# Macaron transformer block: ternary feed-forward, causal multi-head attention, second feed-forward

A Trainium2 kernel in raw Bass, and a series of changes to it. Each change is traced through the code, then its result is given.

The kernel runs four batches through half a ternary feed-forward layer, causal attention with 16 heads, and another half feed-forward layer. `HEAD` prepares batch 0. Each `BODY` pass then runs the 48 attention steps of one batch and overlaps its ending with the front of the next, and `TAIL` finishes the last batch. Projections, transposes, row maxima and residual products are "uses" of four ring banks in PSUM, counted by `ring_full` and `ring_free`, while scores and accumulators have their own banks. Queries and keys are split into high and low parts, written to DRAM scratch and read back stacked into `qst` and `kst`. Every order between engines and DMAs comes from hand-written semaphore counts, and those on uses are derived from `SLOTS` and `filler`.

## The inputs

The reference program's inputs, by name, type and shape:

~~~text
L0_attn_x: float32 [4, 1024, 512]
L0_attn_Wqkv: float32 [512, 1536]
L0_attn_bqkv: float32 [1536]
L0_attn_Wo: float32 [512, 512]
L0_attn_bo: float32 [512]
L0_ffn_weight: float32 [512, 512]
L0_ffn_bias: float32 [512]
~~~

## The kernel

This version passes the check below.

~~~python
from contextlib import ExitStack
import concourse.bass as bass
from concourse import mybir
F32 = mybir.dt.float32
F32R = mybir.dt.float32r
BF16 = mybir.dt.bfloat16
ALU = mybir.AluOpType
ACT = mybir.ActivationFunctionType
AX = mybir.AxisListType.X
P = 128
B, S, D = 4, 1024, 512
HEADS, HD = 16, 32
TILES = S // P
KC = D // P
GROUPS = HEADS // 4
CW = 512
CHUNKS = S // CW
QPC = CW // P
SCALE = float(HD) ** -0.5
EPS_LN = 1e-5
EPS_FFN = 1e-10
NEG = -1e30
KQ = 3 * HD
HI, LO = 0, 1
K_, Q_ = 0, 1
W_COLUMN = {K_: D, Q_: 0}
RING = 4
STEPS = QPC + 2 * QPC
def step_of(i):
    c, kb = (0, i) if i < QPC else (1, i - QPC)
    return c, kb, max(0, P * kb - CW * c)
def diagonal(i):
    c, kb, _ = step_of(i)
    return kb >= QPC * c
def maxima(g, c):
    return [("A", g, h, QPC * c + r, kc) for h in range(4) for r in range(QPC) for kc in range(c + 1)]
def pieces(g):
    return [("P", g, K_, 0), ("P", g, Q_, 0), ("P", g, K_, 1), ("P", g, Q_, 1)]
AHEAD = 24
AHEAD_0 = 24
def share(work, n, i):
    part = work[len(work) * i // n:len(work) * (i + 1) // n]
    return part[:(len(part) + 1) // 2], part[(len(part) + 1) // 2:]
def filler(g, i):
    first, second = [], []
    if i < 2:
        first, second = share(maxima(g, 1)[AHEAD if g else AHEAD_0:], 2, i)
    elif i == 2:
        first = [("M", g, 1)]
    if g + 1 == GROUPS:
        if i >= STEPS - FIRST_SLOT:
            return SLOTS[i - STEPS + FIRST_SLOT], []
        return first, second
    if i < 4:
        return first + second, [pieces(g + 1)[i]]
    first, second = share(maxima(g + 1, 0) + maxima(g + 1, 1)[:AHEAD], STEPS - 4, i - 4)
    return first, second + ([("M", g + 1, 0)] if i == 8 else [])
def norm_parts(g, i):
    if i <= QPC:
        return 2 * g - 1, [i - 1] if g and i else []
    per = 2 if g + 1 == GROUPS else 1
    return 2 * g, [n for n in range(per * (i - QPC - 1), per * (i - QPC)) if n < 4]
def between():
    a, a1 = maxima(0, 0), maxima(0, 1)
    p = pieces(0)
    return [
        [("O", 0)],
        [("O", 1)],
        [("O", 2), ("T3", 0)],
        [("F2", 0), ("O", 3), ("T3", 1)],
        [("F2", 1), ("T3", 2)],
        [("F2", 2), ("T3", 3)],
        [("F2", 3), ("O", 4), ("T1", 0)],
        [("O", 5), ("F1", 0), ("T1", 1)],
        [("O", 6), ("F1", 1), ("T3", 4), ("T1", 2)],
        [("F2", 4), ("O", 7), ("F1", 2), ("T3", 5), ("T1", 3), ("T2", 0)],
        [("F2", 5), ("F1", 3), ("T3", 6), ("T2", 1)],
        [("F2", 6), ("T3", 7), ("T2", 2), ("V", 0)],
        [("F2", 7), ("T1", 4), ("T2", 3), ("V", 1)],
        [("F1", 4), ("T1", 5), p[0]],
        [("F1", 5), ("T1", 6), ("V", 2), p[1]],
        [("F1", 6), ("T1", 7), ("T2", 4), ("V", 3)],
        [("F1", 7), ("T2", 5), ("V", 4)],
        [("T2", 6), a[0], a[1], ("V", 5), a[2], a[3]],
        [("T2", 7), a[4], a[5], a[6], a[7]],
        [a[8], p[2], a[9], a[10], a[11]],
        [a[12], p[3], a[13], a[14], a[15]],
        [("M", 0, 0), ("V", 6)],
        [("V", 7)] + a1[:8],
        a1[8:AHEAD_0],
    ]
SLOTS = between()
FIRST_SLOT = 4
ENDING = ("O", "T3", "F2")
class Order:
    def __init__(self, uses, slots, before, split_before):
        self.slots, self.before, self.split_before = slots, before, split_before
        self.uses = uses
        self.at = {u: n for n, u in enumerate(uses)}
        self.split = {u: n for n, u in enumerate([u for u in uses if u[0] in ("T1", "T2", "T3", "P", "M")])}
        assert len(self.at) == len(uses)
def flat(slots):
    return [u for s in slots for u in s]
SETUP_USES = 6
GROUP_USES = [u for g in range(GROUPS) for i in range(STEPS) for part in filler(g, i) for u in part]
HEAD = Order(flat([[u for u in s if u[0] not in ENDING] for s in SLOTS[FIRST_SLOT:]]),
             [[u for u in s if u[0] not in ENDING] for s in SLOTS], SETUP_USES, 0)
_BASE, _SPLIT = SETUP_USES + len(HEAD.uses), len(HEAD.split)
BODY = Order(GROUP_USES + flat(SLOTS[FIRST_SLOT:]), SLOTS, _BASE, _SPLIT)
TAIL = Order(GROUP_USES + flat([[u for u in s if u[0] in ENDING] for s in SLOTS[FIRST_SLOT:]]),
             [[u for u in s if u[0] in ENDING] for s in SLOTS], _BASE, _SPLIT)
R, NSPLIT = len(BODY.uses), len(BODY.split)
assert R % RING == 0
NEXT_W = [("WV", k) for k in range(KC)] + [("QK", g, j) for g in (0, 1) for j in (K_, Q_)]
WCHUNKS = [("QK", g, j) for g in (2, 3) for j in (K_, Q_)] + [("WO", g) for g in range(KC)] + NEXT_W
W, FIRST_W = len(WCHUNKS), len(NEXT_W)
WAT = {w: FIRST_W + n for n, w in enumerate(WCHUNKS)}
SPLIT_SLOTS = {4: NEXT_W[0], 5: NEXT_W[1], 6: NEXT_W[2], 7: NEXT_W[3], 8: NEXT_W[4], 9: NEXT_W[5],
               20: NEXT_W[6], 21: NEXT_W[7]}
SPLIT_STEPS = {(0, 4): WCHUNKS[0], (0, 5): WCHUNKS[1], (1, 4): WCHUNKS[2], (1, 5): WCHUNKS[3],
               (3, 4): WCHUNKS[4], (3, 5): WCHUNKS[5], (3, 6): WCHUNKS[6], (3, 7): WCHUNKS[7]}
LOAD_STEPS = {(0, 1): WCHUNKS[0], (0, 2): WCHUNKS[1], (1, 1): WCHUNKS[2], (1, 2): WCHUNKS[3],
              (2, 1): WCHUNKS[4], (2, 2): WCHUNKS[5], (3, 5): WCHUNKS[6], (3, 6): WCHUNKS[7]}
NS = 4 * STEPS * GROUPS
NSTEP = STEPS * GROUPS
NDIAG = 2 * QPC * GROUPS
NCH = CHUNKS * GROUPS
def macaron_kernel(nc, x, wqkv, bqkv, wo, bo, wf, bf, out):
    with ExitStack() as ctx:
        def sb(name, shape, dt=F32):
            return ctx.enter_context(nc.sbuf_tensor(name, shape, dt))
        def sem(name):
            return ctx.enter_context(nc.semaphore(name))
        xt = sb("xt", [P, TILES, D])
        wfT = sb("wfT", [P, KC, D], F32R)
        wqk = sb("wqk", [P, 2, 2, KC, P], F32R)
        stage = sb("stage", [P, 2, D])
        hT = sb("hT", [P, 2, KC, S], F32R)
        hts = sb("hts", [P, 2, 2, KC, P], F32R)
        hn = sb("hn", [P, 3, D])
        v = sb("v", [P, TILES, D])
        nat = sb("nat", [P, 2, 2, CW], F32R)
        kst = [sb(f"kst{n}", [P, CHUNKS, 4, CW], F32R) for n in range(2)]
        qst = [sb(f"qst{n}", [P, CHUNKS, 4, CW], F32R) for n in range(2)]
        prob = sb("prob", [P, 2, 4, CW])
        o32 = sb("o32", [P, 4, CW])
        rec = sb("rec", [P, CW])
        junk = sb("junk", [P, 2, CW], BF16)
        mask = sb("mask", [P, CW], BF16)
        ident = sb("ident", [P, P])
        ones = sb("ones", [P, P])
        hb = sb("hb", [P, D])
        bo2 = sb("bo2", [P, D])
        bqk = sb("bqk", [P, 3 * KC])
        small = sb("small", [P, 8])
        st6 = sb("st6", [P, 3, 2, 6])
        mv = sb("mv", [P, 3, TILES, 2])
        ve = sb("ve", [P, 3, TILES])
        rstd = sb("rstd", [P, 3, TILES])
        nmr = sb("nmr", [P, 3, TILES])
        mst = sb("mst", [P, 3, 4 * QPC])
        mcol = sb("mcol", [P, 4 * QPC])
        mrow = sb("mrow", [4 * QPC, 2, 2, P], F32R)
        scr = nc.dram_tensor("stack_scratch", [2, CHUNKS, 2, HD, 4, CW], F32, kind="Internal").ap()
        wvT, woT = qst[1], qst[0]
        bank = [ctx.enter_context(nc.psum_tensor(f"bank{n}", [P, CW], F32)) for n in range(8)]
        sbank, accv, accs = bank[4:6], bank[6], bank[7]
        ring_full, ring_free = sem("ring_full"), sem("ring_free")
        hi_done = sem("hi_done")
        s_full, s_exp = sem("s_full"), sem("s_exp")
        masked, step_used = sem("masked"), sem("step_used")
        acc_free = sem("acc_free")
        rec_done, norm_done = sem("rec_done"), sem("norm_done")
        o_hi, o_split = sem("o_hi"), sem("o_split")
        w_hi, w_split = sem("w_hi"), sem("w_split")
        st_done = [sem(f"st_done{n}") for n in range(3)]
        mv_done = [sem(f"mv_done{n}") for n in range(3)]
        ve_done = [sem(f"ve_done{n}") for n in range(3)]
        rs_done = [sem(f"rs_done{n}") for n in range(3)]
        nm_done = [sem(f"nm_done{n}") for n in range(3)]
        hn_done = [sem(f"hn_done{n}") for n in range(3)]
        xb_done = [sem(f"xb_done{n}") for n in range(3)]
        mcol_done = sem("mcol_done")
        x_in = [sem(f"x_in{t}") for t in range(TILES)]
        x_out = [sem(f"x_out{t}") for t in range(TILES)]
        staged = [sem(f"staged{n}") for n in range(2)]
        scr_in = sem("scr_in")
        stk_in = [[sem(f"stk_in{j}{c}") for c in range(CHUNKS)] for j in range(2)]
        mrow_in = [sem(f"mrow_in{c}") for c in range(CHUNKS)]
        set_wf, set_wo, set_b = sem("set_wf"), sem("set_wo"), sem("set_b")
        set_pool, set_dve = sem("set_pool"), sem("set_dve")
        def used(o, b, u):
            return (0 if o is HEAD else b * R) + (o.before + o.at[u] + 1)
        def started(b):
            return b * R + BODY.before
        def split(o, b, u):
            return (0 if o is HEAD else b * NSPLIT) + (o.split_before + o.split[u] + 1)
        def ring(o, u):
            return bank[(o.before + o.at[u]) % RING][:, :]
        def tile(b, t):
            return b * TILES + (t + 1)
        def exps(b, n):
            return b * NS + (n + 3)
        def stepped(b, n):
            return b * NSTEP + (n + 3)
        def evacuated(b, n):
            return b * NCH + (n + 2)
        def normed(b, n):
            return b * NCH + (n + 2)
        def out_split(b, n):
            return b * NCH + (n + 5)
        def wsplit(o, b, w):
            return NEXT_W.index(w) + 1 if o is HEAD else b * W + (WAT[w] + 1)
        def group(b, g, per):
            return b * (GROUPS * per) + per * (g + 1)
        def source(w):
            if w[0] == "QK":
                at = W_COLUMN[w[2]] + P * w[1]
                return wqkv[:, at:at + P].rearrange("(k p) n -> p k n", p=P)
            if w[0] == "WO":
                return wo[P * w[1]:P * w[1] + P, :]
            return wqkv[P * w[1]:P * w[1] + P, 2 * D:3 * D]
        def target(w, part):
            if w[0] == "QK":
                return wqk[:, part, w[2], :, :].rearrange("p k n -> p (k n)")
            return (woT if w[0] == "WO" else wvT)[:, part, w[1], :]
        def stage_as(w, n):
            return stage[:, n, :].rearrange("p (k n) -> p k n", k=KC) if w[0] == "QK" else stage[:, n, :]
        def blocks(o, u):
            return ring(o, u).rearrange("p (k n) -> p k n", k=KC)
        def bias_of(j, g):
            return bqk[:, KC * (j == K_) + g:KC * (j == K_) + g + 1]
        dve_past, pool_past, sp_past = sem("dve_past"), sem("pool_past"), sem("sp_past")
        block = ctx.enter_context(nc.Block())
        @block.sync
        def _(sp):
            sp.dma_start(prob[:, 0, :, :], wf.rearrange("(k p) n -> p k n", p=P)).then_inc(set_wf, 16)
            sp.dma_start(xt[:, 0, :], x[0, 0:P, :]).then_inc(x_in[0], 16)
            sp.dma_start(hb[:, :], bf.partition_broadcast(P)).then_inc(set_b, 16)
            sp.dma_start(bo2[:, :], bo.partition_broadcast(P)).then_inc(set_b, 16)
            sp.dma_start(bqk[:, :], bqkv.rearrange("(k p) -> p k", p=P), allow_slow_non_contiguous=True).then_inc(set_b, 16)
            sp.dma_start(v[:, 0:KC, :], wo.rearrange("(k p) n -> p k n", p=P)).then_inc(set_wo, 16)
            for t in range(1, TILES):
                sp.dma_start(xt[:, t, :], x[0, P * t:P * t + P, :]).then_inc(x_in[t], 16)
            def load_weights(o, b, w):
                n = wsplit(o, b, w) - 1
                slot = (NEXT_W.index(w) if o is HEAD else WAT[w]) % 2
                if o is not HEAD or NEXT_W.index(w) >= 2:
                    sp.wait_ge(w_split, n - 1)
                sp.dma_start(stage_as(w, slot), source(w)).then_inc(staged[slot], 16)
            def stack(o, b, u, first_free):
                _, g, j, c = u
                nb = b if o.at[u] < len(GROUP_USES) and o is not HEAD else b + 1
                lay = scr[j, c]
                if first_free is not None:
                    sp.wait_ge(s_full, first_free)
                    sp.sem_inc(sp_past, 1)
                sp.wait_ge(hi_done, split(o, b, u))
                sp.dma_start(lay[HI].rearrange("r h n -> h r n"), nat[:, j, HI, :].bitcast(F32)).then_inc(scr_in, 16)
                sp.wait_ge(ring_free, used(o, b, u))
                sp.dma_start(lay[LO].rearrange("r h n -> h r n"), nat[:, j, LO, :].bitcast(F32)).then_inc(scr_in, 16)
                n = pieces(g).index(u)
                sp.wait_ge(scr_in, nb * (GROUPS * 128) + (128 * g + 32 * (n + 1)))
                both = lay.rearrange("l r h n -> (l r) h n")
                dst = (kst, qst)[j][g % 2]
                pair, single = ((0, 2 * HD), (2 * HD, KQ)) if j == K_ else ((HD, KQ), (0, HD))
                sp.dma_start(dst[pair[0]:pair[1], c, :, :].bitcast(F32), both).then_inc(stk_in[j][c], 16)
                sp.dma_start(dst[single[0]:single[1], c, :, :].bitcast(F32), both[0:HD]).then_inc(stk_in[j][c], 16)
            def rows(o, b, u):
                _, g, c = u
                sp.wait_ge(ring_free, used(o, b, u))
                for part in (HI, LO):
                    row = KQ + part
                    sp.dma_start(qst[g % 2][row:row + 1, c, :, :].rearrange("p h n -> p (h n)").bitcast(F32),
                                 mrow[:, c, part, :].bitcast(F32)).then_inc(mrow_in[c], 16)
            def event(o, b, u):
                if u[0] == "P":
                    stack(o, b, u, b * NS + 4 * STEPS * (u[1] - 1) if u[1] >= 2 else None)
                elif u[0] == "M":
                    rows(o, b, u)
                elif u[0] == "F2":
                    t = u[1]
                    sp.wait_ge(ring_free, used(o, b, u))
                    sp.sem_inc(sp_past, 1)
                    sp.dma_start(out[b, P * t:P * t + P, :], xt[:, t, :]).then_inc(x_out[t], 16)
            def slot(o, b, q):
                if o is BODY and q:
                    for u in o.slots[q - 1]:
                        if u[0] == "F2":
                            t = u[1]
                            sp.wait_ge(x_out[t], b * 16 + 16)
                            sp.sem_inc(sp_past, 1)
                            sp.dma_start(xt[:, t, :], x[b + 1, P * t:P * t + P, :]).then_inc(x_in[t], 16)
                for u in o.slots[q]:
                    event(o, b, u)
                if o is not TAIL and q in SPLIT_SLOTS:
                    load_weights(o, b, SPLIT_SLOTS[q])
            def sequence(o, b):
                for g in range(GROUPS):
                    for i in range(STEPS):
                        if g == GROUPS - 1 and i >= STEPS - FIRST_SLOT:
                            slot(o, b, i - STEPS + FIRST_SLOT)
                        else:
                            for part in filler(g, i):
                                for u in part:
                                    event(o, b, u)
                        if (g, i) in LOAD_STEPS:
                            load_weights(o, b, LOAD_STEPS[g, i])
                for q in range(FIRST_SLOT, len(SLOTS)):
                    slot(o, b, q)
            for q in range(FIRST_SLOT, len(SLOTS)):
                slot(HEAD, -1, q)
            with sp.Fori(0, B - 1) as b:
                sequence(BODY, b)
            sequence(TAIL, B - 1)
            for t in range(TILES):
                sp.wait_ge(x_out[t], 16 * B)
        @block.gpsimd
        def _(pool):
            nc.gpsimd.memset(ident[:, :], 0.0).then_inc(set_pool, 1)
            nc.gpsimd.memset(mask[:, :], 0.0).then_inc(set_pool, 1)
            nc.gpsimd.memset(ones[:, :], 1.0).then_inc(set_pool, 1)
            nc.gpsimd.memset(small[:, 4:5], -0.5).then_inc(set_pool, 1)
            pool.wait_ge(set_pool, 4)
            nc.gpsimd.affine_select(out=ident[:, :], in_=ident[:, :], compare_op=ALU.not_equal, fill=1.0, base=0,
                                    pattern=[[-1, P]], channel_multiplier=1).then_inc(set_pool, 1)
            nc.gpsimd.affine_select(out=mask[:, CW - P:CW], in_=mask[:, CW - P:CW], compare_op=ALU.is_ge, fill=NEG,
                                    base=0, pattern=[[-1, P]], channel_multiplier=1).then_inc(set_pool, 1)
            pool.wait_ge(set_pool, 6)
            pool.wait_ge(set_b, 48)
            nc.gpsimd.tensor_scalar(hb[:, :], hb[:, :], 0.5, 0.0, ALU.mult, ALU.add).then_inc(o_split, 4)
            pool.wait_ge(o_split, 4)
            def weights(o, b, w):
                n = NEXT_W.index(w) if o is HEAD else WAT[w]
                slot = n % 2
                pool.wait_ge(staged[slot], (0 if o is HEAD else b * (W * 8)) + 16 * (n // 2 + 1))
                pool.sem_inc(pool_past, 1)
                nc.gpsimd.tensor_copy(target(w, HI), stage[:, slot, :]).then_inc(w_hi, 1)
                pool.wait_ge(w_hi, wsplit(o, b, w))
                nc.gpsimd.tensor_tensor(target(w, LO), stage[:, slot, :], target(w, HI).bitcast(F32), ALU.subtract)\
                    .then_inc(w_split, 1)
            def rsqrt(b, l, t):
                pool.wait_ge(mv_done[l], tile(b, t))
                pool.sem_inc(pool_past, 1)
                nc.gpsimd.tensor_scalar(ve[:, l, t:t + 1], mv[:, l, t, 1:2], 1.0, EPS_LN, ALU.mult, ALU.add)\
                    .then_inc(ve_done[l], 1)
                pool.wait_ge(ve_done[l], tile(b, t))
                nc.gpsimd.tensor_tensor(rstd[:, l, t:t + 1], ve[:, l, t:t + 1], small[:, 4:5], ALU.pow)\
                    .then_inc(rs_done[l], 1)
            def add_bias(b, l, t):
                pool.wait_ge(hn_done[l], tile(b, t))
                nc.gpsimd.tensor_tensor(xt[:, t, :], xt[:, t, :], (bo2 if l == 1 else hb)[:, :], ALU.add)\
                    .then_inc(xb_done[l], 1)
            def split_output(b, n):
                g, c = n // CHUNKS, n % CHUNKS
                pool.wait_ge(norm_done, normed(b, n))
                hi, lo = (hT[:, part, g, CW * c:CW * c + CW] for part in (HI, LO))
                pool.sem_inc(pool_past, 1)
                nc.gpsimd.tensor_copy(hi, o32[:, n % 4, :]).then_inc(o_hi, 1)
                pool.wait_ge(o_hi, b * NCH + (n + 1))
                nc.gpsimd.tensor_tensor(lo, o32[:, n % 4, :], hi.bitcast(F32), ALU.subtract).then_inc(o_split, 1)
            def step(b, g, i):
                if diagonal(i):
                    n = STEPS * g + i
                    off = step_of(i)[2]
                    pool.wait_ge(s_exp, exps(b, 4 * n + 3))
                    part = prob[:, n % 2, :, off:off + P]
                    pool.sem_inc(pool_past, 1)
                    nc.gpsimd.affine_select(out=part, in_=part, compare_op=ALU.is_ge, fill=0.0, base=0,
                                            pattern=[[0, 4], [1, P]], channel_multiplier=-1).then_inc(masked, 1)
            def slot(o, b, q):
                now, before = o.slots[q], o.slots[q - 1] if q else []
                after = o.slots[q + 1] if q + 1 < len(o.slots) else []
                for kind, t in [u for u in now if u[0] in ("F1", "O")]:
                    rsqrt(*((b + 1, 1) if kind == "F1" else (b, 2)), t)
                for t in [u[1] for u in after if u[0] == "T1"]:
                    rsqrt(b + 1, 0, t)
                for t in [u[1] for u in now if u[0] == "T1"]:
                    add_bias(b + 1, 0, t)
                for kind, t in [u for u in before if u[0] in ("F1", "O")]:
                    add_bias(*((b + 1, 1) if kind == "F1" else (b, 2)), t)
                if o is not TAIL and q in SPLIT_SLOTS:
                    if q == FIRST_SLOT and o is BODY:
                        pool.wait_ge(s_full, b * NS + NS)
                    if q == 20:
                        pool.wait_ge(ring_full, used(o, b, pieces(0)[-1]))
                    weights(o, b, SPLIT_SLOTS[q])
                if q == 4 and o is not HEAD:
                    split_output(b, 7)
            def sequence(o, b):
                for g in range(GROUPS):
                    for i in range(STEPS):
                        step(b, g, i)
                        if i == 3 and g == 2:
                            pool.wait_ge(ring_full, used(o, b, pieces(3)[-1]))
                            for n in range(4):
                                split_output(b, n)
                        if i == 9 and g == 2:
                            split_output(b, 4)
                        if i == 5 and g == 3:
                            split_output(b, 5)
                        if i == 7 and g == 3:
                            split_output(b, 6)
                        if (g, i) in SPLIT_STEPS:
                            if i == 4 and g < 2:
                                pool.wait_ge(ring_full, used(o, b, pieces(g + 1)[-1]))
                            if i == 4 and g == 3:
                                pool.wait_ge(s_full, b * NS + 3 * 4 * STEPS)
                            weights(o, b, SPLIT_STEPS[g, i])
                        if g == GROUPS - 1 and i >= STEPS - FIRST_SLOT:
                            slot(o, b, i - STEPS + FIRST_SLOT)
                for q in range(FIRST_SLOT, len(SLOTS)):
                    slot(o, b, q)
            for q in range(FIRST_SLOT, len(SLOTS)):
                slot(HEAD, -1, q)
            with pool.Fori(0, B - 1) as b:
                sequence(BODY, b)
            sequence(TAIL, B - 1)
        @block.vector
        def _(dve):
            def filled(n):
                return dve.wait_ge(ring_full, n)
            wn, wt = prob[:, 0, :, :], prob[:, 1, :, :]
            dve.wait_ge(set_wf, 16)
            nc.vector.tensor_reduce(small[:, 0:1], wn.rearrange("p k n -> p (k n)"), AX, ALU.add,
                                    apply_absolute_value=True).then_inc(set_dve, 1)
            filled(1)
            nc.vector.tensor_scalar(small[:, 1:2], bank[0][:, 0:1], 1.0 / (D * D), None, ALU.mult).then_inc(ring_free, 1)
            dve.wait_ge(ring_free, 1)
            nc.vector.tensor_scalar(small[:, 2:3], small[:, 1:2], EPS_FFN, 0.5, ALU.add, ALU.mult).then_inc(set_dve, 1)
            nc.vector.tensor_scalar(small[:, 5:6], small[:, 1:2], 0.5, None, ALU.mult).then_inc(set_dve, 1)
            dve.wait_ge(set_dve, 3)
            nc.vector.tensor_scalar(small[:, 3:4], small[:, 2:3], -1.0, None, ALU.mult).then_inc(set_dve, 1)
            dve.wait_ge(set_dve, 4)
            flat = [a.rearrange("p k n -> p (k n)") for a in (wn, wt)]
            nc.vector.tensor_scalar(flat[1], flat[0], small[:, 3:4], None, ALU.is_lt).then_inc(set_dve, 1)
            dve.wait_ge(set_dve, 5)
            nc.vector.scalar_tensor_tensor(flat[1], flat[0], small[:, 2:3], flat[1], ALU.is_gt, ALU.subtract)\
                .then_inc(set_dve, 1)
            dve.wait_ge(set_b, 48)
            dve.wait_ge(set_pool, 6)
            for k in range(KC):
                nc.vector.tensor_scalar(o32[:, 0, P * k:P * k + P], ones[:, :], bqk[:, 2 * KC + k:2 * KC + k + 1], None,
                                        ALU.mult).then_inc(set_dve, 1)
            for n in range(2):
                nc.vector.memset(kst[n][KQ:KQ + 2, :, :, :].bitcast(F32), 1.0).then_inc(set_dve, 1)
            nc.vector.memset(rec[:, :], 0.0).then_inc(norm_done, 1)
            dve.wait_ge(norm_done, 1)
            for k in range(KC):
                filled(2 + k)
                nc.vector.tensor_copy(wfT[:, k, :], bank[(1 + k) % RING][:, :]).then_inc(ring_free, 1)
            filled(6)
            nc.vector.tensor_tensor(bo2[:, :], bank[5 % RING][:, :], bo2[:, :], ALU.add).then_inc(ring_free, 1)
            def stats(o, run, b, l, t):
                if l == 0:
                    dve.wait_ge(x_in[t], b * 16 + 16)
                else:
                    dve.wait_ge(ring_free, used(o, run, (("F1", "O")[l - 1], t)))
                s = st6[:, l, t % 2, :]
                nc.vector.bn_stats(s, xt[:, t, :]).then_inc(st_done[l], 1)
                dve.wait_ge(st_done[l], tile(b, t))
                dve.sem_inc(dve_past, 1)
                nc.vector.bn_aggr(mv[:, l, t, :], s).then_inc(mv_done[l], 1)
            def shift(b, l, t):
                dve.wait_ge(rs_done[l], tile(b, t))
                nc.vector.scalar_tensor_tensor(nmr[:, l, t:t + 1], mv[:, l, t, 0:1], -1.0, rstd[:, l, t:t + 1],
                                               ALU.mult, ALU.mult).then_inc(nm_done[l], 1)
            def low(o, b, u, dst, src, hi, first=None):
                dve.wait_ge(hi_done, split(o, b, u))
                if first is None:
                    i = nc.vector.tensor_tensor(dst, src, hi.bitcast(F32), ALU.subtract)
                else:
                    i = nc.vector.scalar_tensor_tensor(dst, src, first[0], hi.bitcast(F32), first[1], ALU.subtract)
                i.then_inc(ring_free, 1)
            def residual(o, b, u, nb, l):
                t = u[1]
                dve.wait_ge(ring_full, used(o, b, u))
                dve.wait_ge(xb_done[l], tile(nb, t))
                if l == 1:
                    nc.vector.tensor_tensor(xt[:, t, :], ring(o, u), xt[:, t, :], ALU.add).then_inc(ring_free, 1)
                else:
                    nc.vector.scalar_tensor_tensor(xt[:, t, :], ring(o, u), small[:, 5:6], xt[:, t, :],
                                                   ALU.mult, ALU.add).then_inc(ring_free, 1)
            def maximum(o, b, u):
                _, g, h, qb, kc = u
                c, r = qb // QPC, qb % QPC
                dve.wait_ge(ring_full, used(o, b, u))
                at = 4 * h + r
                if kc < c:
                    nc.vector.tensor_reduce(mst[:, 1, at:at + 1], ring(o, u), AX, ALU.max).then_inc(ring_free, 1)
                else:
                    n = P * (r + 1)
                    dve.wait_ge(ring_free, used(o, b, u) - 2)
                    dve.sem_inc(dve_past, 1)
                    nc.vector.tensor_tensor_reduce(junk[:, o.at[u] % 2, 0:n], ring(o, u)[:, 0:n], mask[:, CW - n:CW],
                                                   1.0, -3e38, ALU.add, ALU.max, mst[:, 2 * c, at:at + 1])\
                        .then_inc(ring_free, 1)
                if u == maxima(g, 1)[-1]:
                    dve.wait_ge(ring_free, used(o, b, u))
                    nc.vector.tensor_tensor(mcol[:, :], mst[:, 1, :], mst[:, 2, :], ALU.max).then_inc(mcol_done, 1)
            def invert(b, n, part):
                if part == 0:
                    dve.wait_ge(acc_free, evacuated(b, n))
                at = slice(P * part, P * part + P)
                nc.vector.reciprocal(rec[:, at], rec[:, at]).then_inc(rec_done, 1)
            def normalise(b, n):
                dve.wait_ge(rec_done, b * (4 * NCH) + 4 * (n + 1))
                nc.vector.tensor_tensor(o32[:, n % 4, :], o32[:, n % 4, :], rec[:, :], ALU.mult).then_inc(norm_done, 1)
            def use(o, b, u):
                if u[0] == "A":
                    maximum(o, b, u)
                elif u[0] == "V":
                    dve.wait_ge(ring_full, used(o, b, u))
                    nc.vector.tensor_copy(v[:, u[1], :], ring(o, u)).then_inc(ring_free, 1)
                elif u[0] == "P":
                    _, g, j, c = u
                    low(o, b, u, nat[:, j, LO, :], ring(o, u), nat[:, j, HI, :], (bias_of(j, g), ALU.add))
                elif u[0] == "M":
                    c = u[2]
                    low(o, b, u, mrow[:, c, LO, :], ring(o, u)[0:4 * QPC, 0:P], mrow[:, c, HI, :], (-1.0, ALU.mult))
                elif u[0] == "T2":
                    at = slice(P * u[1], P * u[1] + P)
                    low(o, b, u, hT[:, LO, :, at], blocks(o, u), hT[:, HI, :, at])
                elif u[0] in ("T1", "T3"):
                    which = (u[0] == "T3") * 1
                    low(o, b, u, hts[:, which, LO, :, :], blocks(o, u), hts[:, which, HI, :, :])
                else:
                    residual(o, b, u, *{"F1": (b + 1, 0), "O": (b, 1), "F2": (b, 2)}[u[0]])
            def slot(o, b, q, chunk=None):
                parts = 4 if chunk is not None else 0
                for u in o.slots[q]:
                    use(o, b, u)
                    if u[0] == "F1":
                        stats(o, b, b + 1, 1, u[1])
                    if u[0] == "O":
                        stats(o, b, b, 2, u[1])
                for part in range(parts):
                    invert(b, chunk, part)
                if parts:
                    normalise(b, chunk)
                after = [u[1] for u in o.slots[q + 1] if u[0] == "T1"] if q + 1 < len(o.slots) else []
                for t in after:
                    stats(o, b, b + 1, 0, t)
                for kind, t in [u for u in o.slots[q] if u[0] in ("F1", "O")]:
                    shift(*((b + 1, 1) if kind == "F1" else (b, 2)), t)
                for t in after:
                    shift(b + 1, 0, t)
            def sequence(o, b):
                for n in range(NSTEP):
                    g, i = n // STEPS, n % STEPS
                    if g == GROUPS - 1 and i >= STEPS - FIRST_SLOT:
                        slot(o, b, i - STEPS + FIRST_SLOT)
                        continue
                    first, second = filler(g, i)
                    for u in first:
                        use(o, b, u)
                    chunk, parts = norm_parts(g, i)
                    for part in parts:
                        invert(b, chunk, part)
                    for u in second:
                        use(o, b, u)
                    if 3 in parts:
                        normalise(b, chunk)
                for q in range(FIRST_SLOT, len(SLOTS)):
                    slot(o, b, q, NCH - 1 if q == FIRST_SLOT else None)
            for q in range(FIRST_SLOT, len(SLOTS)):
                slot(HEAD, -1, q)
            with dve.Fori(0, B - 1) as b:
                sequence(BODY, b)
            sequence(TAIL, B - 1)
        @block.scalar
        def _(act):
            act.wait_ge(set_pool, 6)
            nc.scalar.activation(small[:, 6:7], ones[:, 0:1], ACT.Exp).then_inc(s_exp, 2)
            nc.scalar.activation(small[:, 7:8], ones[:, 0:1], ACT.Identity).then_inc(acc_free, 1)
            act.wait_ge(set_b, 48)
            def normal(b, l, t):
                act.wait_ge(nm_done[l], tile(b, t))
                nc.scalar.activation(hn[:, l, :], xt[:, t, :], ACT.Identity, bias=nmr[:, l, t:t + 1],
                                     scale=rstd[:, l, t:t + 1]).then_inc(hn_done[l], 1)
            def high(o, b, u):
                kind = u[0]
                act.wait_ge(ring_full, used(o, b, u))
                if kind == "P":
                    _, g, j, c = u
                    n = pieces(g).index(u)
                    if g or n >= 2:
                        nb = b if g else b + 1
                        act.wait_ge(scr_in, nb * (GROUPS * 128) + (128 * g + 32 * (n - 1)))
                    i = nc.scalar.activation(nat[:, j, HI, :], ring(o, u), ACT.Identity, bias=bias_of(j, g))
                elif kind == "M":
                    i = nc.scalar.activation(mrow[:, u[2], HI, :], ring(o, u)[0:4 * QPC, 0:P], ACT.Identity, scale=-1.0)
                elif kind == "T2":
                    i = nc.scalar.activation(hT[:, HI, :, P * u[1]:P * u[1] + P], blocks(o, u), ACT.Identity)
                else:
                    i = nc.scalar.activation(hts[:, (kind == "T3") * 1, HI, :, :], blocks(o, u), ACT.Identity)
                i.then_inc(hi_done, 1)
            def evacuate(b, n):
                act.wait_ge(step_used, stepped(b, n // 2 * STEPS + (QPC - 1, STEPS - 1)[n % 2]))
                act.wait_ge(norm_done, normed(b, n - 1))
                nc.scalar.activation(rec[:, :], accs[:, :], ACT.Identity)
                act.wait_ge(o_split, out_split(b, n - 4))
                nc.scalar.activation(o32[:, n % 4, :], accv[:, :], ACT.Identity).then_inc(acc_free, 1)
            def slot(o, b, q):
                for u in o.slots[q]:
                    if u in o.split:
                        high(o, b, u)
                for kind, t in [u for u in (o.slots[q - 1] if q else []) if u[0] in ("F1", "O")]:
                    normal(*((b + 1, 1) if kind == "F1" else (b, 2)), t)
                for t in [u[1] for u in (o.slots[q + 1] if q + 1 < len(o.slots) else []) if u[0] == "T1"]:
                    normal(b + 1, 0, t)
            def sequence(o, b):
                for n in range(NSTEP):
                    g, i = n // STEPS, n % STEPS
                    off = step_of(i)[2]
                    act.wait_ge(step_used, stepped(b, n - 2))
                    for h in range(4):
                        act.wait_ge(s_full, b * NS + (4 * n + h + 1))
                        nc.scalar.activation(prob[:, n % 2, h, off:CW], sbank[h % 2][:, off:CW], ACT.Exp, scale=SCALE)\
                            .then_inc(s_exp, 1)
                    if g == GROUPS - 1 and i >= STEPS - FIRST_SLOT:
                        slot(o, b, i - STEPS + FIRST_SLOT)
                    else:
                        for part in filler(g, i):
                            for u in part:
                                if u in o.split:
                                    high(o, b, u)
                    if i == 0 and g:
                        evacuate(b, 2 * g - 1)
                    if i == QPC:
                        evacuate(b, 2 * g)
                evacuate(b, NCH - 1)
                for q in range(FIRST_SLOT, len(SLOTS)):
                    slot(o, b, q)
            for q in range(FIRST_SLOT, len(SLOTS)):
                slot(HEAD, -1, q)
            with act.Fori(0, B - 1) as b:
                sequence(BODY, b)
            sequence(TAIL, B - 1)
        @block.tensor
        def _(pe):
            pe.wait_ge(set_pool, 6)
            pe.wait_ge(set_dve, 1)
            nc.tensor.matmul(bank[0][:, 0:1], ones[:, :], small[:, 0:1], start=True, stop=True).then_inc(ring_full, 1)
            pe.wait_ge(set_dve, 6)
            for k in range(KC):
                if k == KC - 1:
                    pe.wait_ge(ring_free, 1)
                for o in range(KC):
                    t = nc.tensor.transpose(bank[(1 + k) % RING][:, P * o:P * o + P], prob[:, 1, o, P * k:P * k + P],
                                            ident[:, :])
                t.then_inc(ring_full, 1)
            pe.wait_ge(set_dve, 6 + KC)
            pe.wait_ge(set_wo, 16)
            pe.wait_ge(ring_free, 2)
            for k in range(KC):
                m = nc.tensor.matmul(bank[5 % RING][:, :], o32[:, 0, P * k:P * k + P], v[:, k, :], start=(k == 0),
                                     stop=(k == KC - 1))
                if k == 0:
                    m.then_inc(step_used, 2)
            m.then_inc(ring_full, 1)
            def products(o, u, left, right):
                terms = [(k, x, y) for k in range(KC) for x, y in ((HI, HI), (LO, HI), (HI, LO))]
                for n, (k, x, y) in enumerate(terms):
                    m = nc.tensor.matmul(ring(o, u)[:, :], left(x, k), right(y, k), start=(n == 0),
                                         stop=(n == len(terms) - 1))
                m.then_inc(ring_full, 1)
            def use(o, b, u):
                kind = u[0]
                pe.wait_ge(ring_free, used(o, b, u) - RING)
                if kind in ("T1", "T2", "T3"):
                    l, t = int(kind[1]) - 1, u[1]
                    pe.wait_ge(hn_done[l], tile(b if l == 2 else b + 1, t))
                    for k in range(KC):
                        m = nc.tensor.transpose(ring(o, u)[:, P * k:P * k + P], hn[:, l, P * k:P * k + P],
                                                ident[:, :])
                    m.then_inc(ring_full, 1)
                elif kind in ("F1", "F2"):
                    t = u[1]
                    pe.wait_ge(ring_free, used(o, b, ("T" + ("1" if kind == "F1" else "3"), t)))
                    for k in range(KC):
                        for part in (HI, LO):
                            m = nc.tensor.matmul(ring(o, u)[:, :], hts[:, (kind == "F2") * 1, part, k, :], wfT[:, k, :],
                                                 start=(k == 0 and part == HI), stop=(k == KC - 1 and part == LO))
                    m.then_inc(ring_full, 1)
                elif kind == "V":
                    t = u[1]
                    pe.wait_ge(ring_free, used(o, b, ("T2", t)))
                    pe.wait_ge(w_split, wsplit(o, b, ("WV", KC - 1)))
                    products(o, u, lambda x, k: hT[:, x, k, P * t:P * t + P], lambda y, k: wvT[:, y, k, :])
                elif kind == "P":
                    _, g, j, c = u
                    if g == 0:
                        pe.wait_ge(ring_free, used(o, b, ("T2", QPC * c + QPC - 1)))
                        pe.wait_ge(w_split, wsplit(o, b, ("QK", g, j)))
                    elif g == 1:
                        pe.wait_ge(w_split, b * W + FIRST_W)
                    else:
                        pe.wait_ge(w_split, wsplit(o, b, ("QK", g, j)))
                    products(o, u, lambda x, k: wqk[:, x, j, k, :], lambda y, k: hT[:, y, k, CW * c:CW * c + CW])
                elif kind == "A":
                    _, g, h, qb, kc = u
                    c, r = qb // QPC, qb % QPC
                    if h == 0 and r == 0 and kc == 0:
                        nb = b if g else b + 1
                        pe.wait_ge(stk_in[K_][c], group(nb, g, 32))
                        pe.wait_ge(stk_in[Q_][c], group(nb, g, 32))
                    n = CW if kc < c else max(2 * P, P * (r + 1))
                    nc.tensor.matmul(ring(o, u)[:, 0:n], qst[g % 2][0:KQ, c, h, P * r:P * r + P],
                                     kst[g % 2][0:KQ, kc, h, 0:n], start=True, stop=True).then_inc(ring_full, 1)
                elif kind == "M":
                    _, g, c = u
                    if c == 0:
                        pe.wait_ge(ring_free, used(o, b, maxima(g, 0)[-1]))
                    else:
                        pe.wait_ge(mcol_done, b * GROUPS + (g + 1))
                    nc.tensor.transpose(ring(o, u)[0:4 * QPC, 0:P], mst[:, 0, :] if c == 0 else mcol[:, :], ident[:, :])\
                        .then_inc(ring_full, 1)
                else:
                    t = u[1]
                    pe.wait_ge(w_split, wsplit(o, b, ("WO", KC - 1)))
                    pe.wait_ge(o_split, out_split(b, NCH - 2 + t // QPC))
                    products(o, u, lambda x, k: hT[:, x, k, P * t:P * t + P], lambda y, k: woT[:, y, k, :])
            def scores(b, n, h):
                g, i = n // STEPS, n % STEPS
                c, kb, off = step_of(i)
                off = min(off, 2 * P)
                if h == 0 and kb == 0:
                    pe.wait_ge(mrow_in[c], group(b, g, 32))
                pe.wait_ge(s_exp, exps(b, 4 * n + h - 2))
                nc.tensor.matmul(sbank[h % 2][:, off:CW], kst[g % 2][0:KQ + 2, kb // QPC, h, P * (kb % QPC):P * (kb % QPC) + P],
                                 qst[g % 2][0:KQ + 2, c, h, off:CW], start=True, stop=True).then_inc(s_full, 1)
            def values(b, n):
                g, i = n // STEPS, n % STEPS
                c, kb, off = step_of(i)
                if kb == 0:
                    pe.wait_ge(acc_free, evacuated(b, 2 * g + c - 1))
                if n == 0:
                    pe.wait_ge(ring_free, started(b))
                if diagonal(i):
                    pe.wait_ge(masked, b * NDIAG + (2 * QPC * g + i % QPC + (QPC if c else 0) + 1))
                else:
                    pe.wait_ge(s_exp, exps(b, 4 * n + 3))
                for h in range(4):
                    nc.tensor.matmul(accv[HD * h:HD * h + HD, off:CW], v[:, kb, P * g + HD * h:P * g + HD * h + HD],
                                     prob[:, n % 2, h, off:CW], start=(kb == 0), stop=(kb == QPC * (c + 1) - 1))
            def sums(b, n):
                c, kb, off = step_of(n % STEPS)
                for h in range(4):
                    m = nc.tensor.matmul(accs[HD * h:HD * h + HD, off:CW], ones[:, 0:HD], prob[:, n % 2, h, off:CW],
                                         start=(kb == 0), stop=(kb == QPC * (c + 1) - 1))
                m.then_inc(step_used, 1)
            def sequence(o, b):
                for n in range(NSTEP):
                    g, i = n // STEPS, n % STEPS
                    first, second = filler(g, i)
                    if g == GROUPS - 1 and i >= STEPS - FIRST_SLOT:
                        first, second = o.slots[i - STEPS + FIRST_SLOT], []
                    scores(b, n, 0)
                    scores(b, n, 1)
                    for u in first:
                        use(o, b, u)
                    if n:
                        values(b, n - 1)
                    scores(b, n, 2)
                    scores(b, n, 3)
                    for u in second:
                        use(o, b, u)
                    if n:
                        sums(b, n - 1)
                values(b, NSTEP - 1)
                sums(b, NSTEP - 1)
                for q in range(FIRST_SLOT, len(SLOTS)):
                    for u in o.slots[q]:
                        use(o, b, u)
            for q in range(FIRST_SLOT, len(SLOTS)):
                for u in HEAD.slots[q]:
                    use(HEAD, -1, u)
            with pe.Fori(0, B - 1) as b:
                sequence(BODY, b)
            sequence(TAIL, B - 1)
_INS = ["L0_attn_x", "L0_attn_Wqkv", "L0_attn_bqkv", "L0_attn_Wo", "L0_attn_bo", "L0_ffn_weight", "L0_ffn_bias"]
_OUTS = [((4, 1024, 512), "float32")]
def kernel(**inputs):
    import numpy as _np
    import concourse.bacc as _bacc
    from concourse import mybir as _mybir
    from concourse.bass_utils import run_bass_kernel_spmd as _run
    nc = _bacc.Bacc("TRN2", target_bir_lowering=False, num_devices=1)
    arrays, args = {}, []
    for name in _INS:
        a = _np.ascontiguousarray(inputs[name])
        arrays[f"in_{name}_dram"] = a
        args.append(nc.dram_tensor(f"in_{name}_dram", a.shape, _mybir.dt.from_np(a.dtype), kind="ExternalInput").ap())
    for i, (shape, dtype) in enumerate(_OUTS):
        dt = _mybir.dt.from_np(_np.dtype(dtype))
        args.append(nc.dram_tensor(f"out_{i}_dram", shape, dt, kind="ExternalOutput").ap())
    macaron_kernel(nc, *args)
    r = _run(nc, [arrays], core_ids=[0])
    got = tuple(r.results[0][f"out_{i}_dram"] for i in range(len(_OUTS)))
    return got[0]
~~~

## The check

Each version is built for the chip and then run in the instruction-level simulator with its race detector on. The run must end, and the outputs must be finite and agree with the reference within bounds. A version can fail by a data race (a PSUM bank conflict among them), a semaphore race, a deadlock, NaN or inf, wrong values, a read of memory that it has not written, or a refusal by the build. The simulator fills memory that was never written with NaN and refuses most reads of bytes that still belong to an earlier tile.

## Change 1, to the kernel above

~~~diff
--- before.py
+++ after.py
@@ -85,9 +85,7 @@
         [("T2", 7), a[4], a[5], a[6], a[7]],
         [a[8], p[2], a[9], a[10], a[11]],
         [a[12], p[3], a[13], a[14], a[15]],
-        [("M", 0, 0), ("V", 6)],
-        [("V", 7)] + a1[:8],
-        a1[8:AHEAD_0],
+        [("M", 0, 0), ("V", 6), ("V", 7)],
     ]
 SLOTS = between()
 FIRST_SLOT = 4
~~~

The change ends the `between` slot list at one slot holding `M` and both last `V` uses, and drops the slots that held `a1[:AHEAD_0]`. Two things are to be checked: whether every column of `mst` that `mcol` reads for group 0 has been written, and whether the group 0 reads of chunk 1 in `kst` and `qst` follow a wait on `stk_in`.

`maxima(0, 1)` lists 32 uses, eight per head. `filler(0, i)` for `i < 2` still takes `maxima(g, 1)[AHEAD if g else AHEAD_0:]` with `AHEAD_0` at 24, so of these 32 only the eight uses of `h` = 3 are issued. `maximum` stores at `at = 4 * h + r`, which gives columns 12 to 15 of `mst[:, 1, :]` and `mst[:, 2, :]`.

In `use`, the `stk_in` wait stands under `if h == 0 and r == 0 and kc == 0`. For group 0's chunk 1 that use was `a1[0]`, which has left the list, so these reads of `qst` and `kst` follow no such wait. SP issues the stack DMAs of that chunk ahead of the `mrow` DMAs that `scores` awaits.

`maxima(0, 1)[-1]` remains, so in batch 0 DVE takes the maximum of `mst[:, 1, :]` and `mst[:, 2, :]` over all 16 columns into `mcol`. Of `mst`, `HEAD` had written only `mst[:, 0, :]`. Columns 0 to 11 of both rows are unwritten under every timing, so this read fails.

Verdict: it reads memory that it has not written, or goes out of bounds.

Result: the version read memory that it had not written, or went out of bounds.

~~~text
RuntimeError: Attempt to read data for sbuf tensor mst (id: 35) accessed memory that's partially uninitialized
~~~

## Change 2, to the kernel above

~~~diff
--- before.py
+++ after.py
@@ -36,32 +36,27 @@
     return [("A", g, h, QPC * c + r, kc) for h in range(4) for r in range(QPC) for kc in range(c + 1)]
 def pieces(g):
     return [("P", g, K_, 0), ("P", g, Q_, 0), ("P", g, K_, 1), ("P", g, Q_, 1)]
-AHEAD = 24
-AHEAD_0 = 24
-def share(work, n, i):
-    part = work[len(work) * i // n:len(work) * (i + 1) // n]
-    return part[:(len(part) + 1) // 2], part[(len(part) + 1) // 2:]
 def filler(g, i):
-    first, second = [], []
-    if i < 2:
-        first, second = share(maxima(g, 1)[AHEAD if g else AHEAD_0:], 2, i)
-    elif i == 2:
-        first = [("M", g, 1)]
+    last = maxima(g, 1) if g == 0 else maxima(g, 1)[16:]
+    cuts = [0, (len(last) + 2) // 3, (2 * len(last) + 2) // 3, len(last)]
+    if i < 3:
+        part = last[cuts[i]:cuts[i + 1]]
+        out = (part[:len(part) // 2], part[len(part) // 2:])
+    elif i == 3:
+        out = ([("M", g, 1)], [])
+    else:
+        out = ([], [])
     if g + 1 == GROUPS:
         if i >= STEPS - FIRST_SLOT:
-            return SLOTS[i - STEPS + FIRST_SLOT], []
-        return first, second
+            out = (SLOTS[i - STEPS + FIRST_SLOT], [])
+        return out
+    a = maxima(g + 1, 0) + maxima(g + 1, 1)[:16]
     if i < 4:
-        return first + second, [pieces(g + 1)[i]]
-    first, second = share(maxima(g + 1, 0) + maxima(g + 1, 1)[:AHEAD], STEPS - 4, i - 4)
-    return first, second + ([("M", g + 1, 0)] if i == 8 else [])
-def norm_parts(g, i):
-    if i <= QPC:
-        return 2 * g - 1, [i - 1] if g and i else []
-    per = 2 if g + 1 == GROUPS else 1
-    return 2 * g, [n for n in range(per * (i - QPC - 1), per * (i - QPC)) if n < 4]
+        return out[0] + [pieces(g + 1)[i]], out[1]
+    at, to = 4 * (i - 4), 4 * (i - 3)
+    return a[at:at + 2], a[at + 2:to] + ([("M", g + 1, 0)] if i == 9 else [])
 def between():
-    a, a1 = maxima(0, 0), maxima(0, 1)
+    a = maxima(0, 0)
     p = pieces(0)
     return [
         [("O", 0)],
@@ -85,9 +80,7 @@
         [("T2", 7), a[4], a[5], a[6], a[7]],
         [a[8], p[2], a[9], a[10], a[11]],
         [a[12], p[3], a[13], a[14], a[15]],
-        [("M", 0, 0), ("V", 6)],
-        [("V", 7)] + a1[:8],
-        a1[8:AHEAD_0],
+        [("M", 0, 0), ("V", 6), ("V", 7)],
     ]
 SLOTS = between()
 FIRST_SLOT = 4
@@ -551,15 +544,18 @@
                     if g == GROUPS - 1 and i >= STEPS - FIRST_SLOT:
                         slot(o, b, i - STEPS + FIRST_SLOT)
                         continue
-                    first, second = filler(g, i)
-                    for u in first:
-                        use(o, b, u)
-                    chunk, parts = norm_parts(g, i)
-                    for part in parts:
+                    chunk = 2 * g - 1 if i == 1 and g else 2 * g if i == QPC + 1 else None
+                    parts = 4 if chunk is not None else 0
+                    done = 0
+                    for part in filler(g, i):
+                        for u in part:
+                            use(o, b, u)
+                            if done < parts:
+                                invert(b, chunk, done)
+                                done += 1
+                    for part in range(done, parts):
                         invert(b, chunk, part)
-                    for u in second:
-                        use(o, b, u)
-                    if 3 in parts:
+                    if parts:
                         normalise(b, chunk)
                 for q in range(FIRST_SLOT, len(SLOTS)):
                     slot(o, b, q, NCH - 1 if q == FIRST_SLOT else None)
@@ -702,7 +698,7 @@
                     _, g, h, qb, kc = u
                     c, r = qb // QPC, qb % QPC
                     if h == 0 and r == 0 and kc == 0:
-                        nb = b if g else b + 1
+                        nb = b + 1 if (g, c) == (0, 0) else b
                         pe.wait_ge(stk_in[K_][c], group(nb, g, 32))
                         pe.wait_ge(stk_in[Q_][c], group(nb, g, 32))
                     n = CW if kc < c else max(2 * P, P * (r + 1))
@@ -730,7 +726,7 @@
                 pe.wait_ge(s_exp, exps(b, 4 * n + h - 2))
                 nc.tensor.matmul(sbank[h % 2][:, off:CW], kst[g % 2][0:KQ + 2, kb // QPC, h, P * (kb % QPC):P * (kb % QPC) + P],
                                  qst[g % 2][0:KQ + 2, c, h, off:CW], start=True, stop=True).then_inc(s_full, 1)
-            def values(b, n):
+            def attend(b, n):
                 g, i = n // STEPS, n % STEPS
                 c, kb, off = step_of(i)
                 if kb == 0:
@@ -741,14 +737,12 @@
                     pe.wait_ge(masked, b * NDIAG + (2 * QPC * g + i % QPC + (QPC if c else 0) + 1))
                 else:
                     pe.wait_ge(s_exp, exps(b, 4 * n + 3))
-                for h in range(4):
-                    nc.tensor.matmul(accv[HD * h:HD * h + HD, off:CW], v[:, kb, P * g + HD * h:P * g + HD * h + HD],
-                                     prob[:, n % 2, h, off:CW], start=(kb == 0), stop=(kb == QPC * (c + 1) - 1))
-            def sums(b, n):
-                c, kb, off = step_of(n % STEPS)
-                for h in range(4):
-                    m = nc.tensor.matmul(accs[HD * h:HD * h + HD, off:CW], ones[:, 0:HD], prob[:, n % 2, h, off:CW],
-                                         start=(kb == 0), stop=(kb == QPC * (c + 1) - 1))
+                first, last = kb == 0, kb == QPC * (c + 1) - 1
+                for acc, values in ((accv, True), (accs, False)):
+                    for h in range(4):
+                        left = v[:, kb, P * g + HD * h:P * g + HD * h + HD] if values else ones[:, 0:HD]
+                        m = nc.tensor.matmul(acc[HD * h:HD * h + HD, off:CW], left, prob[:, n % 2, h, off:CW],
+                                             start=first, stop=last)
                 m.then_inc(step_used, 1)
             def sequence(o, b):
                 for n in range(NSTEP):
@@ -760,16 +754,13 @@
                     scores(b, n, 1)
                     for u in first:
                         use(o, b, u)
-                    if n:
-                        values(b, n - 1)
                     scores(b, n, 2)
                     scores(b, n, 3)
                     for u in second:
                         use(o, b, u)
                     if n:
-                        sums(b, n - 1)
-                values(b, NSTEP - 1)
-                sums(b, NSTEP - 1)
+                        attend(b, n - 1)
+                attend(b, NSTEP - 1)
                 for q in range(FIRST_SLOT, len(SLOTS)):
                     for u in o.slots[q]:
                         use(o, b, u)
~~~

The change rewrites `filler`, drops two slots, interleaves `invert` with the uses, and merges `values` and `sums` into an `attend` that ends each step. Two things are to be checked: whether the `stk_in` count awaited by group 0's chunk 1 maxima belongs to the batch they read, and whether the `acc_free` count awaited in `invert` can be reached without a later vector use.

`stack` adds 32 to `stk_in[j][c]` per piece, so each semaphore gains 128 per batch, and `group(nb, g, 32)` is 128nb + 32(g + 1). `pieces(0)` and `maxima(0, 0)` sit in `SLOTS`, which prepare batch b + 1. All 32 `maxima(0, 1)` now sit in `filler(0, 0)` to `filler(0, 2)`, where b is their own batch. With `nb = b + 1 if (g, c) == (0, 0) else b` they await 128b + 32: every earlier batch's 128, plus this batch's own chunk 1 piece from slots 19 and 20.

`invert` awaits `acc_free` at i = 1 for chunk 2g - 1 and at i = 5 for chunk 2g. ACT evacuates those at i = 0 and i = 4, once `attend` at the end of that PE step raises `step_used`. The vector counts that PE's uses up to that point await come from earlier vector uses, all issued before the `invert`. `evacuate` also awaits `norm_done` of the preceding chunk and, for n of 4 or more, `split_output(b, n - 4)`, which Pool does at g = 2, i = 3. For smaller n, the setup count of 4 and earlier batches suffice. No later vector use is needed.

Verdict: it passes the check.

Result: the version passed the check.

## Change 3, on top of change 2

~~~diff
--- before.py
+++ after.py
@@ -388,11 +388,11 @@
                             pool.wait_ge(ring_full, used(o, b, pieces(3)[-1]))
                             for n in range(4):
                                 split_output(b, n)
-                        if i == 9 and g == 2:
+                        if i == 6 and g == 2:
                             split_output(b, 4)
-                        if i == 5 and g == 3:
+                        if i == 2 and g == 3:
                             split_output(b, 5)
-                        if i == 7 and g == 3:
+                        if i == 6 and g == 3:
                             split_output(b, 6)
                         if (g, i) in SPLIT_STEPS:
                             if i == 4 and g < 2:
@@ -698,7 +698,7 @@
                     _, g, h, qb, kc = u
                     c, r = qb // QPC, qb % QPC
                     if h == 0 and r == 0 and kc == 0:
-                        nb = b + 1 if (g, c) == (0, 0) else b
+                        nb = b if g else b + 1
                         pe.wait_ge(stk_in[K_][c], group(nb, g, 32))
                         pe.wait_ge(stk_in[Q_][c], group(nb, g, 32))
                     n = CW if kc < c else max(2 * P, P * (r + 1))
~~~

The change moves three `split_output` calls to earlier steps and makes every group 0 maximum that waits on `stk_in` use batch index `b + 1`. Two things are to be checked: whether the `norm_done` count awaited by each moved `split_output` can be reached at its new step, and whether the `stk_in` count awaited for group 0's chunk 1 can be reached where those maxima are issued.

DVE normalises chunks 4, 5 and 6 at (g, i) = (2, 5), (3, 1) and (3, 5), and Pool now asks for them at (2, 6), (3, 2) and (3, 6). The evacuations behind them rest on `attend` of steps 27, 35 and 39, whose masks Pool makes before each of these waits. The counts 8b + 6, 8b + 7 and 8b + 8 can be reached.

In the version it starts from, `maxima(0, 1)[0]` is the first use of `filler(0, 0)`, issued with b = 0 in the first pass. `nb = b if g else b + 1` gives 1, so PE awaits `group(1, 0, 32)` = 160 on `stk_in[K_][1]`. `HEAD` supplied 32. The other 128 come from the chunk 1 pieces of groups 1 to 3 and of the next batch, all later PE uses.

PE has issued two scores, so `s_full` is 2. ACT's third Exp of step 0 awaits 3. ACT's `high` for `("P", 1, K_, 0)` comes behind its Exps, so `hi_done` stays at `HEAD`'s 21. SP's `stack` for that piece awaits 22, and the missing `stk_in` DMAs come behind it on SP. PE waits for SP, SP for ACT, and ACT for PE.

Verdict: it deadlocks.

Result: the version deadlocked.

~~~text
DeadlockException: Deadlock detected!
simulate(): machine quiescent with 7 timeline(s) still parked — deadlock:
  Core 0: ACT waits for PE, PE waits for SP, SP waits for ACT.
  The program has branches, so an instruction said to be still to come may never run.
  Core 0: ACT is stuck at I-4638 (Activation, kernel.py:615): s_full (Sem103) is 2 and must be >= 3. PE I-6898 (Matmult, kernel.py:727) adds 1 on each pass of its loop, and PE is stuck in that loop at I-6915; 383 more instructions would add to it.
  Core 0: PE is stuck at I-6915 (EventSemaphore, just before kernel.py:705): stk_in01 (Sem156) is 32 and must be >= 160. SP I-164 (DMACopy, kernel.py:260) would add 16, but comes 20 instructions after I-120, where SP is stuck; 13 more instructions would add to it.
[cut]
~~~
